# Ordering of the clipped input coefficients between the Vector and GpSimd engines in the scan set-up

A Trainium2 kernel in raw Bass, reviewed for correctness before it was run.

## The reference

~~~python
import numpy as np
import jax
import jax.numpy as jnp
def _softmax(x, axis=-1):
    return jax.nn.softmax(x, axis=axis)
def _gelu(x):
    return jax.nn.gelu(x, approximate=True)
def _silu(x):
    return jax.nn.silu(x)
def _sigmoid(x):
    return jax.nn.sigmoid(x)
def _layernorm(x, axis=-1, eps=1e-05):
    m = jnp.mean(x, axis=axis, keepdims=True)
    v = jnp.var(x, axis=axis, keepdims=True)
    return (x - m) / jnp.sqrt(v + eps)
def _scatter_add(tgt, idx, src, axis=0):
    return tgt.at[idx].add(src)
def _segment_sum(src, seg, n):
    return jax.ops.segment_sum(src, seg, n)
kernel_name = 'mk_decoder_postln_d1_seqx_r4_83625c'
def setup_inputs(seed: int=0):
    np.random.seed(seed)
    _w = jnp.asarray
    def _rec_inputs():
        import jax
        import jax.numpy as jnp
        _rk = jax.random.key(seed)
        x = -0.0002928 + 1 * jax.random.normal(jax.random.fold_in(_rk, 1), (4, 512, 256), jnp.float32)
        _lenS = 512 - jax.random.randint(jax.random.fold_in(_rk, 7), (4,), 0, max(1, 512 // 4) + 1, jnp.int32)
        _lenS2 = 512 - jax.random.randint(jax.random.fold_in(_rk, 8), (4,), 0, max(1, 512 // 4) + 1, jnp.int32)
        _ctx_1024P = jax.random.normal(jax.random.fold_in(_rk, 11), (4, 16, 256), jnp.float32)
        _ctx_1024c = jax.random.dirichlet(jax.random.fold_in(_rk, 511), 0.3 * jnp.ones((16,), jnp.float32), (4, 512))
        _ctx_1024t = jnp.einsum('bsk,bkd->bsd', _ctx_1024c, _ctx_1024P)
        _ctx_1024t = _ctx_1024t * jax.lax.rsqrt(jnp.mean(jnp.square(_ctx_1024t)) + 1e-12) * 0.953939
        ctx_1024 = -1.39393e-06 + 0.999914 * (_ctx_1024t + 0.3 * jax.random.normal(jax.random.fold_in(_rk, 611), (4, 512, 256), jnp.float32))
        return (x, ctx_1024)
    x, ctx_1024 = _rec_inputs()
    def _L0_attn_setup():
        import jax, jax.numpy as jnp
        import numpy as np
        D_MODEL = 256
        D_STATE = 16
        D_CONV = 4
        EXPAND = 2
        D_INNER = EXPAND * D_MODEL
        DT_MIN, DT_MAX = (0.001, 0.1)
        BATCH, SEQ = (4, 512)
        def _silu(v):
            return v * jax.nn.sigmoid(v)
        key = jax.random.key(seed)
        ks = jax.random.split(key, 5)
        x = jax.random.normal(ks[0], (BATCH, SEQ, D_MODEL), jnp.float32)
        W_in = jax.random.normal(ks[1], (2 * D_INNER, D_MODEL), jnp.float32) / np.sqrt(D_MODEL)
        conv_w = jax.random.normal(ks[2], (D_INNER, D_CONV), jnp.float32) / np.sqrt(D_CONV)
        conv_b = jnp.zeros((D_INNER,), jnp.float32)
        W_xproj = jax.random.normal(ks[3], (2 * D_STATE + 1, D_INNER), jnp.float32) / np.sqrt(D_INNER)
        A_log = jnp.log(jnp.arange(1, D_STATE + 1, dtype=jnp.float32))
        D_param = jnp.ones((D_INNER,), jnp.float32)
        W_out = jax.random.normal(ks[4], (D_MODEL, D_INNER), jnp.float32) / np.sqrt(D_INNER)
        return dict(x=x, W_in=W_in, conv_w=conv_w, conv_b=conv_b, W_xproj=W_xproj, A_log=A_log, D_param=D_param, W_out=W_out)
    _L0_attn_all = _L0_attn_setup()
    _L0_attn_in = {k: v for k, v in _L0_attn_all.items() if k in ('W_in', 'conv_w', 'conv_b', 'W_xproj', 'A_log', 'D_param', 'W_out')}
    del _L0_attn_all
    def _L0_xattn_setup():
        import jax, jax.numpy as jnp
        import numpy as np
        EPS_BACKEND = 1e-06
        NORM_EPS = 1e-06
        NUM_HEADS = 4
        def _mlstm_forward(q, k, v, ig_kernel, ig_bias, fg_kernel, fg_bias, outnorm_weight):
            B, S, E = q.shape
            NH = ig_bias.shape[0]
            DH = E // NH
            gate_input = jnp.concatenate([q, k, v], axis=-1)
            igate = gate_input @ ig_kernel + ig_bias
            fgate = gate_input @ fg_kernel + fg_bias
            qh = q.reshape(B, S, NH, DH).transpose(0, 2, 1, 3)
            kh = k.reshape(B, S, NH, DH).transpose(0, 2, 1, 3)
            vh = v.reshape(B, S, NH, DH).transpose(0, 2, 1, 3)
            ig = igate.transpose(0, 2, 1)
            fg = fgate.transpose(0, 2, 1)
            log_fg = jax.nn.log_sigmoid(fg)
            cums = jnp.concatenate([jnp.zeros((B, NH, 1), log_fg.dtype), jnp.cumsum(log_fg, axis=-1)], axis=-1)
            fg_mat = cums[..., :, None] - cums[..., None, :]
            mask = jnp.tril(jnp.ones((S + 1, S + 1), bool))
            fg_mat = jnp.where(mask, fg_mat, -jnp.inf)[..., 1:, 1:]
            log_D = fg_mat + ig[..., None, :]
            max_log_D = jnp.max(log_D, axis=-1, keepdims=True)
            D = jnp.exp(log_D - max_log_D)
            qk = jnp.einsum('bnsd,bntd->bnst', qh, kh) / jnp.sqrt(jnp.float32(DH))
            C = qk * D
            normalizer = jnp.maximum(jnp.abs(C.sum(-1, keepdims=True)), jnp.exp(-max_log_D))
            h = jnp.einsum('bnst,bntd->bnsd', C / (normalizer + EPS_BACKEND), vh)
            h = h.transpose(0, 2, 1, 3)
            mean = h.mean(-1, keepdims=True)
            var = h.var(-1, keepdims=True)
            hn = (h - mean) * jax.lax.rsqrt(var + NORM_EPS) * outnorm_weight
            return hn.reshape(B, S, E)
        key = jax.random.key(seed)
        ks = jax.random.split(key, 8)
        B, S, E, NH = (2, 512, 256, NUM_HEADS)
        DH = E // NH
        q = jax.random.normal(ks[0], (B, S, E), jnp.float32)
        k = jax.random.normal(ks[1], (B, S, E), jnp.float32)
        v = jax.random.normal(ks[2], (B, S, E), jnp.float32)
        ig_kernel = jax.random.normal(ks[3], (3 * E, NH), jnp.float32) * 0.02
        fg_kernel = jax.random.normal(ks[4], (3 * E, NH), jnp.float32) * 0.02
        ig_bias = jax.random.normal(ks[5], (NH,), jnp.float32) * 0.1
        fg_bias = jnp.linspace(3.0, 6.0, NH, dtype=jnp.float32)
        outnorm_weight = jnp.ones((NH, DH), jnp.float32)
        return {'q': q, 'k': k, 'v': v, 'ig_kernel': ig_kernel, 'ig_bias': ig_bias, 'fg_kernel': fg_kernel, 'fg_bias': fg_bias, 'outnorm_weight': outnorm_weight}
    _L0_xattn_all = _L0_xattn_setup()
    _L0_xattn_in = {k: v for k, v in _L0_xattn_all.items() if k in ('ig_kernel', 'ig_bias', 'fg_kernel', 'fg_bias', 'outnorm_weight')}
    del _L0_xattn_all
    def _L0_ffn_setup():
        import jax, jax.numpy as jnp
        import numpy as np
        E = 8
        JITTER = 0.01
        def _sparse_mixer_routing(logits):
            top_vals, top_idx = jax.lax.top_k(logits, 2)
            eidx = jnp.arange(logits.shape[-1])
            def _multiplier(thr, base_logits, idx):
                factor = jnp.maximum(jnp.abs(logits), thr)
                mask = (thr - logits) / factor > 2.0 * JITTER
                probs = jax.nn.softmax(jnp.where(mask, -jnp.inf, base_logits), axis=-1)
                return jnp.take_along_axis(probs, idx, axis=-1)
            mult1 = _multiplier(top_vals[:, :1], logits, top_idx[:, :1])
            scat = jnp.where(eidx[None, :] == top_idx[:, :1], -jnp.inf, logits)
            mult2 = _multiplier(top_vals[:, 1:2], scat, top_idx[:, 1:2])
            return (jnp.concatenate([mult1, mult2], axis=-1), top_idx)
        key = jax.random.key(seed)
        ks = jax.random.split(key, 5)
        H, F = (256, 1024)
        scale = 0.02
        return {'hidden_states': jax.random.normal(ks[0], (1, 512, H), jnp.float32), 'gate_w': jax.random.normal(ks[1], (H, E), jnp.float32) * scale, 'w1': jax.random.normal(ks[2], (E, H, F), jnp.float32) * scale, 'w2': jax.random.normal(ks[3], (E, F, H), jnp.float32) * scale, 'w3': jax.random.normal(ks[4], (E, H, F), jnp.float32) * scale}
    _L0_ffn_all = _L0_ffn_setup()
    _L0_ffn_in = {k: v for k, v in _L0_ffn_all.items() if k in ('gate_w', 'w1', 'w2', 'w3')}
    del _L0_ffn_all
    return {'x': x, 'ctx_1024': ctx_1024, 'L0_attn_W_in': _L0_attn_in['W_in'], 'L0_attn_conv_w': _L0_attn_in['conv_w'], 'L0_attn_conv_b': _L0_attn_in['conv_b'], 'L0_attn_W_xproj': _L0_attn_in['W_xproj'], 'L0_attn_A_log': _L0_attn_in['A_log'], 'L0_attn_D_param': _L0_attn_in['D_param'], 'L0_attn_W_out': _L0_attn_in['W_out'], 'L0_xattn_ig_kernel': _L0_xattn_in['ig_kernel'], 'L0_xattn_ig_bias': _L0_xattn_in['ig_bias'], 'L0_xattn_fg_kernel': _L0_xattn_in['fg_kernel'], 'L0_xattn_fg_bias': _L0_xattn_in['fg_bias'], 'L0_xattn_outnorm_weight': _L0_xattn_in['outnorm_weight'], 'L0_ffn_gate_w': _L0_ffn_in['gate_w'], 'L0_ffn_w1': _L0_ffn_in['w1'], 'L0_ffn_w2': _L0_ffn_in['w2'], 'L0_ffn_w3': _L0_ffn_in['w3']}
def reference(x, ctx_1024, L0_attn_W_in, L0_attn_conv_w, L0_attn_conv_b, L0_attn_W_xproj, L0_attn_A_log, L0_attn_D_param, L0_attn_W_out, L0_xattn_ig_kernel, L0_xattn_ig_bias, L0_xattn_fg_kernel, L0_xattn_fg_bias, L0_xattn_outnorm_weight, L0_ffn_gate_w, L0_ffn_w1, L0_ffn_w2, L0_ffn_w3):
    import jax
    import jax.numpy as jnp
    def _L0_attn_ref(x, W_in, conv_w, conv_b, W_xproj, A_log, D_param, W_out):
        import jax, jax.numpy as jnp
        import numpy as np
        D_MODEL = 256
        D_STATE = 16
        D_CONV = 4
        EXPAND = 2
        D_INNER = EXPAND * D_MODEL
        DT_MIN, DT_MAX = (0.001, 0.1)
        BATCH, SEQ = (4, 512)
        def _silu(v):
            return v * jax.nn.sigmoid(v)
        b, l, d = x.shape
        xz = x @ W_in.T
        x_proj, z = jnp.split(xz, 2, axis=-1)
        xp = jnp.pad(x_proj, ((0, 0), (D_CONV - 1, 0), (0, 0)))
        x_conv = conv_b + sum((xp[:, k:k + l, :] * conv_w[:, k] for k in range(D_CONV)))
        x_conv = _silu(x_conv)
        x_dbl = x_conv @ W_xproj.T
        Bmat = x_dbl[..., :D_STATE]
        Cmat = x_dbl[..., D_STATE:2 * D_STATE]
        dt = jnp.clip(jax.nn.softplus(x_dbl[..., -1]), DT_MIN, DT_MAX)
        A = -jnp.exp(A_log)
        def step(h, inp):
            x_t, dt_t, B_t, C_t = inp
            dt_A = jnp.clip(dt_t[:, None] * A, -20.0, 0.0)
            A_bar = jnp.exp(dt_A)[:, None, :]
            B_bar = jnp.clip(dt_t[:, None] * B_t, -10.0, 10.0)[:, None, :]
            h = jnp.clip(A_bar * h + B_bar * x_t[:, :, None], -100.0, 100.0)
            y_t = jnp.einsum('bds,bs->bd', h, C_t)
            return (h, y_t)
        h0 = jnp.zeros((b, D_INNER, D_STATE), x.dtype)
        xs = (jnp.swapaxes(x_conv, 0, 1), jnp.swapaxes(dt, 0, 1), jnp.swapaxes(Bmat, 0, 1), jnp.swapaxes(Cmat, 0, 1))
        _, ys = jax.lax.scan(step, h0, xs)
        y = jnp.swapaxes(ys, 0, 1)
        y = y * _silu(z) + x_conv * D_param
        return y @ W_out.T
    def _L0_xattn_ref(q, k, v, ig_kernel, ig_bias, fg_kernel, fg_bias, outnorm_weight):
        import jax, jax.numpy as jnp
        import numpy as np
        EPS_BACKEND = 1e-06
        NORM_EPS = 1e-06
        NUM_HEADS = 4
        def _mlstm_forward(q, k, v, ig_kernel, ig_bias, fg_kernel, fg_bias, outnorm_weight):
            B, S, E = q.shape
            NH = ig_bias.shape[0]
            DH = E // NH
            gate_input = jnp.concatenate([q, k, v], axis=-1)
            igate = gate_input @ ig_kernel + ig_bias
            fgate = gate_input @ fg_kernel + fg_bias
            qh = q.reshape(B, S, NH, DH).transpose(0, 2, 1, 3)
            kh = k.reshape(B, S, NH, DH).transpose(0, 2, 1, 3)
            vh = v.reshape(B, S, NH, DH).transpose(0, 2, 1, 3)
            ig = igate.transpose(0, 2, 1)
            fg = fgate.transpose(0, 2, 1)
            log_fg = jax.nn.log_sigmoid(fg)
            cums = jnp.concatenate([jnp.zeros((B, NH, 1), log_fg.dtype), jnp.cumsum(log_fg, axis=-1)], axis=-1)
            fg_mat = cums[..., :, None] - cums[..., None, :]
            mask = jnp.tril(jnp.ones((S + 1, S + 1), bool))
            fg_mat = jnp.where(mask, fg_mat, -jnp.inf)[..., 1:, 1:]
            log_D = fg_mat + ig[..., None, :]
            max_log_D = jnp.max(log_D, axis=-1, keepdims=True)
            D = jnp.exp(log_D - max_log_D)
            qk = jnp.einsum('bnsd,bntd->bnst', qh, kh) / jnp.sqrt(jnp.float32(DH))
            C = qk * D
            normalizer = jnp.maximum(jnp.abs(C.sum(-1, keepdims=True)), jnp.exp(-max_log_D))
            h = jnp.einsum('bnst,bntd->bnsd', C / (normalizer + EPS_BACKEND), vh)
            h = h.transpose(0, 2, 1, 3)
            mean = h.mean(-1, keepdims=True)
            var = h.var(-1, keepdims=True)
            hn = (h - mean) * jax.lax.rsqrt(var + NORM_EPS) * outnorm_weight
            return hn.reshape(B, S, E)
        return _mlstm_forward(q, k, v, ig_kernel, ig_bias, fg_kernel, fg_bias, outnorm_weight)
    def _L0_ffn_ref(hidden_states, gate_w, w1, w2, w3):
        import jax, jax.numpy as jnp
        import numpy as np
        E = 8
        JITTER = 0.01
        def _sparse_mixer_routing(logits):
            top_vals, top_idx = jax.lax.top_k(logits, 2)
            eidx = jnp.arange(logits.shape[-1])
            def _multiplier(thr, base_logits, idx):
                factor = jnp.maximum(jnp.abs(logits), thr)
                mask = (thr - logits) / factor > 2.0 * JITTER
                probs = jax.nn.softmax(jnp.where(mask, -jnp.inf, base_logits), axis=-1)
                return jnp.take_along_axis(probs, idx, axis=-1)
            mult1 = _multiplier(top_vals[:, :1], logits, top_idx[:, :1])
            scat = jnp.where(eidx[None, :] == top_idx[:, :1], -jnp.inf, logits)
            mult2 = _multiplier(top_vals[:, 1:2], scat, top_idx[:, 1:2])
            return (jnp.concatenate([mult1, mult2], axis=-1), top_idx)
        B, S, H = hidden_states.shape
        x = hidden_states.reshape(-1, H)
        logits = x @ gate_w
        mult, sel = _sparse_mixer_routing(logits)
        w = jnp.sum(mult[:, :, None] * (sel[:, :, None] == jnp.arange(E)[None, None, :]), axis=1)
        h = jax.nn.silu(jnp.einsum('th,ehf->etf', x, w1)) * jnp.einsum('th,ehf->etf', x, w3)
        out = jnp.einsum('etf,efh,te->th', h, w2, w)
        return out.reshape(B, S, H)
    x = _layernorm(x + _L0_attn_ref(x, L0_attn_W_in, L0_attn_conv_w, L0_attn_conv_b, L0_attn_W_xproj, L0_attn_A_log, L0_attn_D_param, L0_attn_W_out), axis=-1)
    x = _layernorm(x + _L0_xattn_ref(x, ctx_1024, ctx_1024, L0_xattn_ig_kernel, L0_xattn_ig_bias, L0_xattn_fg_kernel, L0_xattn_fg_bias, L0_xattn_outnorm_weight), axis=-1)
    x = _layernorm(x + _L0_ffn_ref(x, L0_ffn_gate_w, L0_ffn_w1, L0_ffn_w2, L0_ffn_w3), axis=-1)
    return x
_drawn_inputs = setup_inputs
def setup_inputs(seed=0):
    import zlib
    import numpy as np
    out = dict(_drawn_inputs(seed))
    spreads = {'L0_attn_conv_b': (0.0, 0.1),
     'L0_attn_D_param': (1.0, 0.2),
     'L0_xattn_outnorm_weight': (1.0, 0.2)}
    factors = {}
    for name, (base, spread) in spreads.items():
        noise = np.random.default_rng([zlib.crc32(name.encode()), seed]).standard_normal(out[name].shape)
        drawn = base * np.exp(spread * noise) if base else spread * noise
        out[name] = jnp.asarray(drawn.astype(out[name].dtype))
    for name, factor in factors.items():
        out[name] = (out[name] * factor).astype(out[name].dtype)
    return out
~~~

## The kernel before

This version failed with a data race:

~~~text
RaceCondition: Single-core race (core 0)
READ(region2) without proper synchronization with prior op WRITE(region2) which is DVE instruction #81, but this READ is only synchronized with DVE instructions through #79.
Prior Instruction I-3436 : DVE TensorScalarPtr wait:S[dve_step]>=49 out=[dt.float32@region2_set+2064:[[8256, 128], [1, 256]]] in=[dt.float32@region2_set+2064:[[8256, 128], [1, 256]], -10, 10] op0=AluOpType.max reverse0=False op1=AluOpType.min reverse1=False apply_transpose=False is_tensor_scalar_addr=False is_scalar_tensor_tensor=False is_tensor_tensor_scan=False negate_second_output=False  update:S[dve_step]++1
Current Instruction I-504 :  PL TensorTensor wait:S[cumexp_done]>=3 out=[dt.float32@region2_set+6800:[[8256, 128], [32, 16], [1, 16]]] in=[dt.float32@region2_set+6800:[[8256, 128], [32, 16], [1, 16]], dt.float32@region2_set+2064:[[8256, 128], [1, 256]]] op=AluOpType.mult  update:S[factors_done]++1
~~~

Parts that the change does not touch are left out, as marked.

~~~python
from contextlib import ExitStack
import concourse.bass as bass
from concourse import mybir
F32 = mybir.dt.float32
F32R = mybir.dt.float32r
BF16 = mybir.dt.bfloat16
I32 = mybir.dt.int32
ALU = mybir.AluOpType
ACT = mybir.ActivationFunctionType
AX_X = mybir.AxisListType.X
RMAX = bass.bass_isa.ReduceOp.max
P = 128
B, S, D = 4, 512, 256
T = B * S
NQ = S // P
NT = T // P
KD = D // P
DI = 2 * D
NJ = DI // P
NS, NSP = 16, 32
TAPS = 4
NX = 2 * NS + 1
CH = 32
NC = P // CH
H = 4
DH = D // H
DV = DH + 1
E, F = 8, 1024
HALF = F // 2
NB = (2 * T + E * (P - 1)) // P + 1
NB += NB % 2
REGION = T + P
ROW = D + 4
WCOLS = 2 * KD * F + (F // P) * D
SURE = 2 * T // P // 2
DT_MIN, DT_MAX = 0.001, 0.1
CLIP = 100.0
JITTER2 = 0.02
BIG = 3.0e38
HORNER = 10
GATES_LAST = (B - 1) * NJ
UNITS = tuple((NQ * b, NQ) for b in range(B - 1)) + ((NT - NQ, NQ - 1), (NT - 1, 1))
TURN_AT = {NQ * (b + 2): b for b in range(B - 2)}
RANK_AT = {i + 2: b for i, b in TURN_AT.items()}
KEEP = 4
LO_PARTS = 12
LONG = 2
BUSY = (4, 6, 4, 6)
CBUFS = 6
KW_POOL = 3
STATE_LIMIT, DECAY_LIMIT = 99.0, 80.0
def decoder_kernel(nc, x, xT, ctx, ctxT, w_inT, conv_w, conv_b, w_xT, a_log, d_param, w_outT, gate_k, gate_b,
                   outnorm, router_w, w_exp, out):
    slots = nc.dram_tensor("slots", [(E * REGION) + P, ROW], F32).ap()
    total = nc.dram_tensor("total", [T + P, D], F32).ap()
    yscan = nc.dram_tensor("scan_out", [P, B, NJ, S], F32).ap()
    coef = nc.dram_tensor("scan_coef", [S, 3 * B * NS], F32).ap()
    with ExitStack() as stack:
        def sb(name, cols, dt=F32):
            return stack.enter_context(nc.sbuf_tensor(name, [P, cols], dt))
        def sem(name):
            return stack.enter_context(nc.semaphore(name))
# ... lines 63 to 65 left out
        with ExitStack() as early:
            region1, region2, region3, region4 = (
                early.enter_context(nc.sbuf_tensor(f"region{k + 1}", [P, n], F32))[:, :] for k, n in enumerate((n1, n2, n3, n4)))
        with nc.sbuf_tensor("under_wstage", [P, n1 + n2 + n3], F32), nc.sbuf_tensor("wstage", [P, WCOLS], F32) as raw:
# ... lines 70 to 98 left out
        vabs = carve(region2, at, (NT, NSP))
        bbar = carve(region2, at, (NT, NS))
        behind = carve(region2, at, (P,))
        ediff = carve(region2, at, (NC - 1, NT, NS))
# ... lines 103 to 122 left out
        tot_at = NJ * T - 2 * NQ * H * DV
        assert max(at[0], late) <= tot_at, at
        tot = carve(region3, [tot_at], (2, NQ, H, DV))
        at = [0]
# ... lines 127 to 256 left out
        bank = [stack.enter_context(nc.psum_tensor(f"bank{k}", [P, 512], F32)) for k in range(8)]
# ... lines 258 to 297 left out
        plan("R", 6)
        def plan_front(i):
            if i % NQ == 0:
                plan(("H", i // NQ), 2)
            plan(("nm", i), 5)
            plan(("sA", i), (6, 0)[i % 2])
            plan(("sB", i), (7, 1)[i % 2])
        def halves(u):
            first, n = UNITS[u]
            return [range(i, min(i + 2, first + n)) for i in range(first, first + n, 2)]
        def plan_turn2(u):
            for o in range(len(halves(u))):
                plan(("x2t", u, o), 3 if u < B - 2 else 6 + o)
        plan_front(0)
        for i in range(NT):
            if i + 1 < NT:
                plan_front(i + 1)
            if i in TURN_AT:
                plan_turn2(TURN_AT[i])
            if i in RANK_AT:
                plan(("rk", RANK_AT[i]), 2)
            plan(("num", i), 4)
            if i in TURN_AT:
                plan(("lg", TURN_AT[i]), 2)
        plan_turn2(B - 2)
        plan(("lg", B - 2), 2)
        plan(("rk", B - 2), 2)
        for u in range(B - 1, len(UNITS)):
            plan_turn2(u)
            plan(("lg", u), 2 + u - (B - 1))
        plan(("rk", B - 1), 2)
        WPARTS = 6
        WPART = WCOLS // WPARTS
        SPLIT_HI, SPLIT_LO = 0, 6
        ACT_PART = 2 * WCOLS // 3
        def hi_of(off):
            return wslot(off)[:, 0:WCOLS]
        def lo_of(off):
            return wslot(off)[:, WCOLS:2 * WCOLS]
        filled = [sem(f"bank{k}_filled") for k in range(8)]
        drained = [sem(f"bank{k}_drained") for k in range(8)]
        ld_conv, ld_x, ld_small, ld_ctx = (sem(f"{n}_loaded") for n in ("conv", "x", "small", "ctx"))
        ld_win, ld_xT = [sem(f"win{n}_loaded") for n in range(2)], [sem(f"xT{b}_loaded") for b in range(B)]
        consts_done = sem("consts_done")
        pool_step, dve_step, act_step = sem("pool_step"), sem("dve_step"), sem("act_step")
        tap_done, conv_done, xc_done = sem("tap_done"), sem("conv_done"), sem("xc_done")
        zs_done = sem("zs_done")
        vmin_done, exp_done, dtA_done = sem("vmin_done"), sem("exp_done"), sem("dtA_done")
        aneg_done = sem("aneg_done")
        cumexp_done = sem("cumexp_done")
        la_done, ra_done, factors_done, guard_in = (sem(n) for n in ("la_done", "ra_done", "factors_done", "guard_in_done"))
        guard_done, guard_red, bad_done, scan_checked = (sem(n) for n in ("guard_done", "guard_reduced", "bad_done", "scan_checked"))
        hst_done, mt_done, y_copied, gated = sem("hst_done"), sem("mt_done"), sem("y_copied"), sem("gated")
        x1_done, gk_done, mneg_done, pads_known = sem("x1_done"), sem("gk_done"), sem("mneg_done"), sem("pads_known")
        gabs_done, gexp_done, lf_done, a_done, mrow_done, z_done, args_done, fac_done = (sem(n) for n in (
            "gabs_done", "gln_done", "lf_done", "a_done", "mrow_done", "zsel_done", "args_done", "fac_done"))
        vones_done, kw_done, kw_first = sem("vones_done"), sem("kw_done"), sem("kw_first_done")
        prob_done, heads_done, resid_done, x2_done = (sem(n) for n in ("prob_done", "heads_done", "resid_done", "x2_done"))
        var_done, rs_done = sem("var_done"), sem("rs_done")
        scale2_done = sem("norm2_scale_done")
        picks_done, rexp_in, rexp_done, row_done, scattered = (sem(n) for n in (
            "picks_done", "router_exp_in", "router_exp_done", "row_done", "scattered"))
        tables_done, events_done, padded = sem("tables_done"), sem("events_done"), sem("padded")
        fb_dma, fb_step, fb_gate, fb_out = (sem(f"fallback_{n}") for n in ("dma", "step", "gate", "out"))
        w_loaded, w_hi, w_ready, w_again, w_step = (sem(n) for n in ("w_loaded", "w_hi", "w_ready", "w_again", "w_step"))
        w_lo, w_part, w_rest, pool_gate, act_gate = (sem(n) for n in ("w_lo", "w_part", "w_rest", "pool_gate", "act_gate"))
        xg_loaded = [sem(f"xg{s}_loaded") for s in range(2)]
        (xg_turned, xgh_done, xgT_done, meta_step, meta_done, up_done, sil_done, mid_done, turned, hTh_done, hTl_done, y_done,
         rid_done, yout_done) = (sem(n) for n in (
             "xg_turned", "xgh_done", "xgT_done", "meta_step", "meta_done", "up_done", "silu_done", "mid_done", "h_turned",
             "hTh_done", "hTl_done", "y_done", "rid_done", "yout_done"))
        y_sent = [sem(f"y{s}_sent") for s in range(2)]
        total_set = sem("total_set")
        y_back = [sem(f"yback{b}_loaded") for b in range(B)]
        shift_done, fin_done, out_done = sem("shift_done"), sem("fin_done"), sem("out_done")
        def wait_filled(eng, item):
            k, n = place[item]
            eng.wait_ge(filled[k], n + 1)
        def wait_drained(eng, item):
            k, n = place[item]
            eng.wait_ge(drained[k], n + 1)
        def drain(item, ins):
            ins.then_inc(drained[place[item][0]], 1)
        def ps(item):
            return bank[place[item][0]]
        def bc(ap, axis, shape):
            return ap.unsqueeze(axis).to_broadcast(shape)
        block = stack.enter_context(nc.Block())
        @block.sync
        def _(sp):
            w_in, xk = w_inT.rearrange("(k p) m -> p k m", p=P), xT.rearrange("(k p) t -> p k t", p=P)
            def input_of(b):
                part = slice(b * S, (b + 1) * S)
                sp.dma_start(xcol[:, :, part], xk[:, :, part]).then_inc(ld_xT[b], 16)
            sp.dma_start(winT[:, :, 0:DI], w_in[:, :, 0:DI]).then_inc(ld_win[0], 16)
            input_of(0)
            sp.dma_start(winT[:, :, DI:], w_in[:, :, DI:]).then_inc(ld_win[1], 16)
            input_of(1)
            sp.dma_start(convw, conv_w.rearrange("(j p) k -> p j k", p=P)).then_inc(ld_conv, 16)
# ... lines 397 to 458 left out
        def scan_step_by_step(pool):
# ... lines 460 to 464 left out
            dst = coef.rearrange("(q p) (w b n) -> w b p q n", p=P, w=3, b=B)
            for w, src in enumerate((abar[:, :, 0:NS], bbar, xdbl[:, :, NS:2 * NS])):
                for b in range(B):
                    pool.dma_start(dst[w, b], src.rearrange("p (q b) n -> p b q n", b=B)[:, b]).then_inc(fb_dma, 16)
# ... lines 469 to 481 left out
            with pool.Fori(0, S // per) as it:
# ... lines 483 to 485 left out
                for s in range(per):
# ... lines 487 to 497 left out
                    pool.sem_inc(fb_gate, 1)
                    step(pool.tensor_scalar(fb_h, fb_h, CLIP, -CLIP, ALU.min, ALU.max))
                    step(pool.tensor_tensor(fb_t, fb_h, bc(c[:, 2], 2, full), ALU.mult))
                    for w in (8, 4):
# ... lines 502 to 508 left out
            pool.dma_start(yx[:, 0:B, :], yscan.rearrange("p b j t -> p b (j t)")).then_inc(fb_out, 16)
            pool.wait_ge(fb_out, 16 * (S // per + 1))
        @block.gpsimd
        def _(pool):
            count = [0]
            def link(ins):
                count[0] += 1
                ins.then_inc(pool_step, 1)
                pool.wait_ge(pool_step, count[0])
            def keep(ap, pattern, base, cm, op=ALU.is_ge, fill=0.0, out=None):
                link(pool.affine_select(out=out if out is not None else ap, in_=ap, pattern=pattern, compare_op=op,
                                        fill=fill, base=base, channel_multiplier=cm))
            link(pool.memset(ident[:, :], 0.0))
            keep(ident[:, :], [[-1, P]], 0, 1, ALU.not_equal, 1.0)
            link(pool.memset(ones[:, :], 1.0))
            keep(ones[:, :], [[1, P]], 0, -1, out=tri[:, :])
            keep(tri[:, :].rearrange("p (c t) -> p c t", t=CH), [[-CH, NC], [0, CH]], 0, 1,
                 out=tri32[:, :].rearrange("p (c t) -> p c t", t=CH))
            keep(ones[:, :], [[-1, P]], -1, 1, out=behind)
            keep(behind.rearrange("p (c t) -> p c t", t=CH), [[CH, NC], [0, CH]], CH - 1, -1,
                 out=rest[:, :].rearrange("p (c t) -> p c t", t=CH))
            for r in range(NC - 1):
                keep(tri[:, :], [[0, P]], -CH * (r + 1), 1, out=since[:, r * P:(r + 1) * P])
            keep(ones[:, 0:NC - 1], [[-CH, NC - 1]], 0, 1, out=mask_la[:, :])
            keep(mask_la[:, :], [[CH, NC - 1]], CH - 1, -1)
            keep(ones[:, 0:NC - 1], [[-CH, NC - 1]], -CH, 1, out=mask_ra[:, :])
            link(pool.memset(ones16[:, :], 1.0))
            keep(ones16[:, :], [[1, P]], 0, -1, ALU.is_gt, out=before16[:, :])
            link(pool.memset(never16[:, :], 0.0))
            keep(never16[:, :], [[-1, P]], 0, 1, ALU.not_equal, -1.0e30)
            link(pool.memset(neghalf, -0.5))
            link(pool.iota(eid[:, :], [[1, E]], base=0, channel_multiplier=0, allow_small_or_imprecise_dtypes=True))
            link(pool.iota(eoff[:, :], [[REGION, E]], base=0, channel_multiplier=0, allow_small_or_imprecise_dtypes=True))
            link(pool.iota(tokid[:, :], [[P, NT]], base=0, channel_multiplier=1, allow_small_or_imprecise_dtypes=True))
            link(pool.iota(steps128[:, :], [[P, NT]], base=0, channel_multiplier=0, allow_small_or_imprecise_dtypes=True))
            link(pool.iota(blkid[:, :], [[1, NB + 2]], base=0, channel_multiplier=0, allow_small_or_imprecise_dtypes=True))
            link(pool.memset(zero[:, :], 0.0))
            link(pool.memset(padrow[:, :], 0.0))
            link(pool.iota(padrow[:, D:D + 1], [[0, 1]], base=T, channel_multiplier=1, allow_small_or_imprecise_dtypes=True))
            link(pool.memset(padrow[:, D + 1:D + 2], -1.0))
            for t in (dtA, abar, vabs, la, ra, lb, rb, rc, wt):
                link(pool.memset(t, 0.0))
            link(pool.memset(atleast[:, 1:E], 0.0))
            pool.memset(atleast[:, 0:1], -1.0).then_inc(consts_done, 1)
            link(pool.memset(headneg[0][:, :], 0.0))
            for n in range(3):
                for b in range(B):
                    keep(headneg[max(n - 1, 0) if b == 0 else n][:, :], [[-1, H]], -(NSP * b + (2 - n) * H), 1, ALU.not_equal,
                         -1.0, out=headneg[n][:, :])
            for t, other, ready in ((wt, bbar, 3), (lb, bbar, 5), (rb, xdbl[:, :, NS:2 * NS], 6), (rc, xdbl[:, :, NS:2 * NS], 7)):
                pool.wait_ge(cumexp_done, ready)
                pool.tensor_tensor(t[:, :, 0:NS], t[:, :, 0:NS], other, ALU.mult).then_inc(factors_done, 1)
            pool.wait_ge(guard_done, 1)
            pool.partition_all_reduce(guardall, guard, P, RMAX).then_inc(guard_red, 1)
            pool.wait_ge(bad_done, 1)
            with pool.If(pool.value_load(bad[0:1, 0:1], min_val=0, max_val=1) > 0):
                scan_step_by_step(pool)
            pool.sem_inc(scan_checked, 1)
            asked = [0]
            def rsqrt(n, at=0):
                asked[0] += 1
                pool.wait_ge(var_done, asked[0])
                pool.tensor_tensor(rsy[:, at:at + n], rsv[:, at:at + n], neghalf.to_broadcast([P, n]), ALU.pow).then_inc(rs_done, 1)
            for b in range(B):
                if b == B - 1:
                    pool.wait_ge(gated, NJ * B)
                    link(pool.memset(hs, 0.0))
                rsqrt(NQ)
            for item in (("laT", 0), ("laT", 1), ("raT", 0), ("raT", 1)):
                wait_filled(pool, item)
            wait_drained(pool, "cumD")
            pool.memset(vaug[:, :, :, DH:DV], 1.0).then_inc(vones_done, 1)
            pool.wait_ge(fac_done, 1)
            pool.wait_ge(ld_ctx, 16 * (1 + H))
            pairs = [(s, c) for c in range(1, NQ) for s in range(c)]
            for n, (s, c) in enumerate(pairs[0:KW_POOL]):
                ins = pool.tensor_tensor(kw[:, n], vaug[:, s, :, 0:DH], bc(fac[:, NQ - 1 + n, 0, :], 2, [P, H, DH]), ALU.mult)
            ins.then_inc(kw_first, 1)
            def head_weights(u):
                pool.wait_ge(heads_done, u + 1)
                first, n = UNITS[u]
                rows = hbuf[:, first % NQ:first % NQ + n].rearrange("p q h d -> p q (h d)")
                here = xtok[:, first:first + n, 0:D]
                link(pool.tensor_tensor(rows, rows, bc(onw[:, :], 1, [P, n, D]), ALU.mult))
                pool.tensor_tensor(here, here, rows, ALU.add).then_inc(resid_done, 1)
            def scatter(tiles, g):
                pool.wait_ge(row_done, g + 1)
                for i in tiles:
                    for k in range(2):
                        pool.indirect_dma_start(
                            out=slots, out_offset=bass.IndirectOffsetOnAxis(ap=pos[:, k, i:i + 1], axis=0),
                            in_=xtok[:, i, :], in_offset=None).then_inc(scattered, 16)
            def low_weights(first, n):
                for k in range(first, first + n):
                    part = slice(k * WPART, (k + 1) * WPART)
                    pool.tensor_tensor(lo_of(slot_at[0])[:, part], wstage[:, part], hi_of(slot_at[0]).bitcast(F32)[:, part],
                                       ALU.subtract).then_inc(w_lo, 1)
            rsqrt(NQ * H)
            head_weights(0)
# ... lines 608 to 651 left out
            def next_off(g):
                return pool.value_load(tab_noff[0:1, bass.ds(g, 1)], min_val=0, max_val=max(slot_at))
            def next_high(g):
                event, off = event_of(g), next_off(g)
# ... lines 656 to 709 left out
        def _(act):
# ... lines 711 to 754 left out
            act.activation(ediff[:, 0:2], ps("cumB")[:, :].rearrange("p (r i n) -> p r i n", r=2, n=NS),
                           ACT.Exp).then_inc(cumexp_done, 1)
            wait_filled(act, "cumC")
            act.activation(ediff[:, 2], cum("cumC", 0), ACT.Exp).then_inc(cumexp_done, 1)
            act.activation(wt[:, :, 0:NS], cum("cumC", 1), ACT.Exp).then_inc(cumexp_done, 1)
            wait_filled(act, "cumD")
            act.activation(la[:, :, 3 * NS:4 * NS], cum("cumD", 0), ACT.Exp).then_inc(cumexp_done, 1)
            drain("cumD", act.activation(dec, ps("cumD")[:, 256:256 + NQ], ACT.Exp))
            wait_filled(act, "cumA")
            act.activation(lb[:, :, 0:NS], cum("cumA", 0), ACT.Exp, scale=-1.0).then_inc(cumexp_done, 1)
            act.activation(rb[:, :, 0:NS], cum("cumA", 0), ACT.Exp).then_inc(cumexp_done, 1)
            act.activation(rc[:, :, 0:NS], cum("cumA", 1), ACT.Exp).then_inc(cumexp_done, 1)
            for item, dst in (("abT", hst[:, 0]), (("raT", 0), raT[:, 0]), (("raT", 1), raT[:, 1]), ("lbT", lbT), ("rbT", rbT),
                              ("gcT", gcT), (("laT", 0), laT[:, 0]), (("laT", 1), laT[:, 1])):
# ... lines 769 to 821 left out
            def norm2_turned(u):
                for o, tiles in enumerate(halves(u)):
                    wait_filled(act, ("x2t", u, o))
                    if u and o == 0:
                        wait_filled(act, ("lg", min(u - 1, B - 2)))
                    n, q = len(tiles), tiles[0] % NQ
                    drain(("x2t", u, o), act.copy(x2c[:, q:q + n], ps(("x2t", u, o))[:, 0:n * D].rearrange(
# ... lines 829 to 910 left out
            def next_high(g):
                event = act.value_load(tab_event[0:1, bass.ds(g, 1)], min_val=1, max_val=E - 1)
                off = act.value_load(tab_noff[0:1, bass.ds(g, 1)], min_val=0, max_val=max(slot_at))
                if not isinstance(g, int) or g:
                    act.wait_ge(y_done, g)
# ... lines 916 to 941 left out
        def _(dve):
            count = [0]
            def link(ins):
                count[0] += 1
                ins.then_inc(dve_step, 1)
                dve.wait_ge(dve_step, count[0])
            def note(ins, s, value):
                ins.then_inc(s, 1)
                dve.wait_ge(s, value)
            def convolve(n):
                j = n % NJ
                src, dst = ps(("xp", n)), cbuf[:, n % CBUFS]
                dve.wait_ge(tap_done, n + 1)
                for late in range(1, TAPS):
                    k = TAPS - 1 - late
                    ins = dve.scalar_tensor_tensor(dst[:, late:S], src[:, 0:S - late], convw[:, j, k:k + 1], dst[:, late:S],
                                                   ALU.mult, ALU.add)
                    if k:
                        link(ins)
                note(ins, conv_done, n + 1)
                dve.sem_inc(drained[place[("xp", n)][0]], 1)
            def scan_inputs(b):
                wait_filled(dve, ("xd", b))
                drain(("xd", b), dve.tensor_copy(xdbl.rearrange("p (q b) n -> p b q n", b=B)[:, b],
                                                 ps(("xd", b))[:, 0:NQ * NX].rearrange("p (q n) -> p q n", n=NX)))
            def largest_input(b):
                for q in range(NQ):
                    wait_drained(dve, ("xt", NQ * b + q))
                    ins = dve.tensor_reduce(xmax[:, B * q + b:B * q + b + 1], xct(b, q), AX_X, ALU.max,
                                            apply_absolute_value=True)
                return ins
            dve.wait_ge(ld_conv, 16 * 3)
            for n in range(B * NJ):
                convolve(n)
                if n % NJ == 2 and n > NJ:
                    scan_inputs(n // NJ - 1)
                    if n < (B - 1) * NJ:
                        link(largest_input(n // NJ - 1))
            dve.wait_ge(consts_done, 1)
            link(largest_input(B - 2))
            scan_inputs(B - 1)
            for b in range(B):
                wait_drained(dve, ("xd", b))
            note(dve.tensor_scalar(horner, xdbl[:, :, 2 * NS], -2.0, None, ALU.min), vmin_done, 1)
            dve.wait_ge(exp_done, 2)
            link(dve.tensor_scalar(aneg, aneg, -1.0, None, ALU.mult))
            link(dve.tensor_scalar(horner, expv, (-1.0) ** (HORNER + 1) / HORNER, None, ALU.mult))
            for k in range(HORNER - 1, 0, -1):
                link(dve.scalar_tensor_tensor(horner, horner, (-1.0) ** (k + 1) / k, expv, ALU.add, ALU.mult))
            link(dve.tensor_scalar(dtv, horner, DT_MIN, DT_MAX, ALU.max, ALU.min))
            full = [P, NT, NS]
            link(dve.tensor_tensor(dtA[:, :, 0:NS], bc(dtv, 2, full), bc(aneg, 1, full), ALU.mult))
            note(dve.tensor_scalar(dtA[:, :, 0:NS], dtA[:, :, 0:NS], -20.0, 0.0, ALU.max, ALU.min), dtA_done, 1)
            link(dve.tensor_tensor(bbar, xdbl[:, :, 0:NS], bc(dtv, 2, full), ALU.mult))
            link(dve.tensor_scalar(bbar, bbar, -10.0, 10.0, ALU.max, ALU.min))
            cmat = xdbl[:, :, NS:2 * NS]
            link(dve.scalar_tensor_tensor(vabs[:, :, 0:NS], bbar, -1.0, bbar, ALU.mult, ALU.max))
            link(largest_input(B - 1))
            note(dve.tensor_tensor(vabs[:, :, 0:NS], vabs[:, :, 0:NS], bc(xmax, 2, full), ALU.mult), guard_in, 1)
            dve.wait_ge(cumexp_done, 2)
            dve.sem_inc(drained[place["cumB"][0]], 1)
            for r in range(NC - 1):
                ins = dve.scalar_tensor_tensor(ra[:, :, r * NS:(r + 1) * NS], ediff[:, r], mask_ra[:, r:r + 1],
                                               cmat, ALU.mult, ALU.mult)
            note(ins, ra_done, 1)
            dve.wait_ge(cumexp_done, 4)
            dve.sem_inc(drained[place["cumC"][0]], 1)
            for r in range(NC - 1):
                ins = dve.scalar_tensor_tensor(la[:, :, r * NS:(r + 1) * NS], la[:, :, 3 * NS:4 * NS], mask_la[:, r:r + 1],
                                               bbar, ALU.mult, ALU.mult)
            link(ins)
            note(dve.memset(la[:, :, 3 * NS:4 * NS], 0.0), la_done, 1)
            wait_filled(dve, "cumA")
            link(dve.tensor_reduce(guard[:, 1:2], ps("cumA")[:, 0:256], AX_X, ALU.min, negate=True))
            dve.wait_ge(cumexp_done, 7)
            dve.sem_inc(drained[place["cumA"][0]], 1)
            wait_drained(dve, "abT")
            wait_filled(dve, "vbT")
            drain("vbT", dve.tensor_tensor_scan(hst[:, 1], hst[:, 0], ps("vbT")[:, :], 0.0, ALU.mult, ALU.add))
            wait_drained(dve, "vbT")
            note(dve.tensor_reduce(guard[:, 0:1], hst[:, 1], AX_X, ALU.max), guard_done, 1)
            wait_drained(dve, "cumD")
            for q in range(NQ - 1):
                wait_filled(dve, ("S", q))
                if q == 0:
                    ins = dve.tensor_copy(hst[:, 0], ps(("S", 0))[:, :])
                else:
                    ins = dve.scalar_tensor_tensor(hst[:, q], hst[:, q - 1], dec[:, q:q + 1], ps(("S", q))[:, :],
                                                   ALU.mult, ALU.add)
                drain(("S", q), ins)
                wait_drained(dve, ("S", q))
            dve.sem_inc(hst_done, 1)
            dve.wait_ge(guard_red, 1)
            link(dve.tensor_scalar(guardall[:, 0:1], guardall[:, 0:1], STATE_LIMIT, None, ALU.is_lt))
            link(dve.scalar_tensor_tensor(guardall[:, 0:1], guardall[:, 1:2], DECAY_LIMIT, guardall[:, 0:1],
                                          ALU.is_lt, ALU.mult))
            note(dve.tensor_scalar(bad[:, :], guardall[:, 0:1], -1.0, 1.0, ALU.mult, ALU.add), bad_done, 1)
            def mix(b):
                m1 = ps(("M1", b))[:, :].rearrange("p (q t) -> p q t", t=P)
                mt = mts[:, b % 2]
                wait_filled(dve, ("M1", b))
                if b >= 2:
                    wait_filled(dve, ("y", b - 2, NJ - 1))
                drain(("M1", b), dve.tensor_tensor(mt, m1, bc(tri32[:, :], 1, [P, NQ, P]), ALU.mult))
# ... lines 1046 to 1048 left out
            def gate(b):
                for j in range(NJ):
                    part = slice(b * S, (b + 1) * S)
                    wait_drained(dve, ("y", b, j))
                    link(dve.tensor_tensor(zs[:, j, part], zs[:, j, part], ybuf(b, j), ALU.mult))
                    note(dve.scalar_tensor_tensor(zs[:, j, part], xc[:, j, part], dpar[:, j:j + 1], zs[:, j, part],
                                                  ALU.mult, ALU.add), gated, NJ * b + j + 1)
            asked = [0]
# ... lines 1057 to 1079 left out
            def norm1(b):
# ... lines 1081 to 1094 left out
                for half in range(2):
                    note(norm_apply(first + 2 * half, 2, 2 * half, asked_as), x1_done, 2 * b + half + 1)
            dve.wait_ge(ld_x, 32)
            dve.wait_ge(ld_small, 16 * 6)
# ... lines 1099 to 1120 left out
            wait_drained(dve, "g3")
            note(dve.scalar_tensor_tensor(lfa, gt[:, :, H:2 * H], -1.0, gt[:, :, H:2 * H], ALU.mult, ALU.max), gabs_done, 1)
            dve.wait_ge(gexp_done, 1)
            link(dve.scalar_tensor_tensor(lfb, gt[:, :, H:2 * H], 0.0, lfa, ALU.min, ALU.subtract))
            lf4 = lfb.rearrange("p (b q) h -> p b q h", b=B)
            for q in range(1, NQ):
# ... lines 1127 to 1132 left out
            for r in range(3):
                ins = dve.tensor_copy(apad[:, :, r * H:(r + 1) * H].rearrange("p (q b) h -> p b q h", b=B),
                                      av.rearrange("p (b q) h -> p b q h", b=B))
            note(ins, a_done, 1)
            wait_filled(dve, "aT")
            note(dve.tensor_tensor_scan(mrow, ps("aT")[:, :], zero[:, :].to_broadcast([P, S]), -BIG, ALU.max, ALU.add), mrow_done, 1)
            dve.sem_inc(drained[place["aT"][0]], 1)
            note(dve.tensor_tensor(zsel, bc(ident[:, :], 1, [P, NQ, P]), bc(mrow[:, P - 1:S:P], 2, [P, NQ, P]), ALU.mult),
                 z_done, 1)
            wait_drained(dve, "mT")
# ... lines 1143 to 1154 left out
            for q in range(NQ):
                cq = cumS.rearrange("p (b q) h -> p b q h", b=B)[:, :, q, :]
                ins = dve.scalar_tensor_tensor(emx.rearrange("p (b q) h -> p b q h", b=B)[:, :, q, :], cq, -1.0,
                                               mS[:, q, :, 0:H], ALU.mult, ALU.subtract)
            note(ins, args_done, 1)
            dve.tensor_reduce(lastpart[:, :], headneg[0][:, :], AX_X, ALU.add)
            link(dve.tensor_reduce(notfirst[:, :], headneg[1][:, :], AX_X, ALU.add))
# ... lines 1162 to 1201 left out
            def head_stats(u):
# ... lines 1203 to 1206 left out
                for i in range(first, first + n):
                    wait_drained(dve, ("num", i))
                link(dve.scalar_tensor_tensor(dn, tt[:, :, :, DH], -1.0, tt[:, :, :, DH], ALU.mult, ALU.max))
                link(dve.tensor_tensor(dn, dn, emx[:, first:first + n, :], ALU.max))
                link(dve.tensor_scalar(dn, dn, 1e-6, None, ALU.add))
                dve.scalar_tensor_tensor(dn, dn, 1e-6, dn, ALU.mult, ALU.mult)
# ... lines 1213 to 1229 left out
            def head_weights(u):
# ... lines 1231 to 1234 left out
                link(dve.tensor_tensor(rows, rows, bc(onw[:, :], 1, [P, n, D]), ALU.mult))
                note(dve.tensor_tensor(here, here, rows, ALU.add), resid_done, u + 1)
            def norm2_stats(u):
                first, n = UNITS[u]
# ... lines 1239 to 1254 left out
            def pick(k):
                full, values = [P, NQ, E], lg2[:, k]
                link(dve.tensor_reduce(top[:, k], values, AX_X, ALU.max))
                link(dve.tensor_tensor(cand, values, bc(top[:, k], 2, full), ALU.not_equal))
                link(dve.scalar_tensor_tensor(cand, cand, float(E), bc(eid[:, :], 1, full), ALU.mult, ALU.add))
                link(dve.tensor_reduce(chosen[:, k], cand, AX_X, ALU.min))
                link(dve.tensor_tensor(hot[:, k], bc(chosen[:, k], 2, full), bc(eid[:, :], 1, full), ALU.is_equal))
            def route_first(g):
                tiles = slice(NQ * g, NQ * (g + 1))
                dve.scalar_tensor_tensor(labs, lg2[:, 0], -1.0, lg2[:, 0], ALU.mult, ALU.max)
                pick(0)
                dve.tensor_copy(xtok[:, tiles, D + 1], chosen[:, 0])
                link(dve.scalar_tensor_tensor(lg2[:, 1], hot[:, 0], -BIG, lg2[:, 0], ALU.mult, ALU.add))
            def route_second(g):
                tiles = slice(NQ * g, NQ * (g + 1))
                pick(1)
                note(dve.tensor_tensor(picks[:, tiles, :], hot[:, 0], hot[:, 1], ALU.add), picks_done, g + 1)
            def route_gates(g):
                full = [P, 2, NQ, E]
                tops = bc(top, 3, full)
                dve.tensor_tensor(gap, tops, bc(lg2[:, 0], 1, full), ALU.subtract)
                link(dve.tensor_tensor(far, tops, bc(labs, 1, full), ALU.max))
                link(dve.scalar_tensor_tensor(far, far, JITTER2, gap, ALU.mult, ALU.is_lt))
                link(dve.tensor_tensor(gap, lg2, tops, ALU.subtract))
                dve.scalar_tensor_tensor(expo, far, -1.0e30, gap, ALU.mult, ALU.add).then_inc(rexp_in, 1)
            def route_place(g):
# ... lines 1281 to 1292 left out
                link(dve.reciprocal(sums, sums))
                note(dve.tensor_copy(xtok[:, tiles, D + 2:D + 4], sums.rearrange("p k i -> p i k")), row_done, g + 1)
            dve.wait_ge(consts_done, 1)
            weights(0)
# ... lines 1297 to 1352 left out
            link(dve.scalar_tensor_tensor(sblk[:, :], blkid[:, :], float(P), sblk[:, :], ALU.mult, ALU.add))
            link(dve.tensor_scalar(sblk[:, :], sblk[:, :], float(E * REGION), None, ALU.min))
            dve.tensor_copy(tab_slot[:, :], sblk[:, :])
            dve.tensor_reduce(eblk[:, :], cmpb, AX_X, ALU.add)
            link(dve.tensor_tensor(cmpe, cmpb[:, 0:NB, :], bc(hasblk[:, :], 1, [P, NB, E]), ALU.mult))
            dve.tensor_scalar(ringg[:, 0:1], cumev[:, E - 1:E], -1.0, None, ALU.add)
            link(dve.tensor_reduce(evblk[:, :], cmpe, AX_X, ALU.add))
            link(dve.tensor_scalar(evblk[:, :], evblk[:, :], ringg[:, 0:1], None, ALU.min))
            dve.tensor_copy(tab_event[:, :], evblk[:, :])
            dve.tensor_copy(ringf[:, 0:1], evblk[:, 0:1])
# ... lines 1363 to 1369 left out
            link(dve.tensor_scalar(ringg[:, 1:2], ringg[:, 0:1], 2.0, -2.0, ALU.mult, ALU.add))
            note(dve.tensor_copy(tab_n[:, :], ringg[:, 0:3]), tables_done, 1)
            link(dve.tensor_scalar(tab_noff[:, :], tab_event[:, :], 1, None, ALU.bitwise_and))
            dve.tensor_scalar(tab_noff[:, :], tab_noff[:, :], float(slot_at[0] - slot_at[1]), float(slot_at[1]),
# ... lines 1374 to 1377 left out
            link(dve.tensor_reduce(ringf[:, 0:E + 2], cmp2, AX_X, ALU.add))
            link(dve.tensor_scalar(ringf[:, 0:E + 2], ringf[:, 0:E + 2], float(E - 1), None, ALU.min))
            note(dve.tensor_copy(tab_ev[:, :], ringf[:, 0:E + 2]), events_done, 1)
            def row_meta(g, s):
                m = meta[:, s]
# ... lines 1383 to 1448 left out
        def _(pe):
# ... lines 1450 to 1780 left out
            THREE = ((0, 0), (0, 1), (1, 0))
# ... lines 1782 to 1823 left out
            def offset_of(event):
                return ((event & 1) * (slot_at[1] - slot_at[0]) + slot_at[0]).with_bounds(min_val=0, max_val=max(slot_at))
            def pair(p):
                off = None
# ... lines 1828 to 1857 left out
_INS = ["x", "xT", "ctx", "ctxT", "w_inT", "conv_w", "conv_b", "w_xT", "a_log", "d_param", "w_outT", "gate_k", "gate_b",
        "outnorm", "router_w", "w_exp"]
def kernel(**inputs):
# ... lines 1861 to 1879 left out
    for name in _INS:
        v = np.ascontiguousarray(laid[name])
        arrays[f"in_{name}"] = v
        args.append(nc.dram_tensor(f"in_{name}", v.shape, mybir.dt.from_np(v.dtype), kind="ExternalInput").ap())
    args.append(nc.dram_tensor("out", (T, D), F32, kind="ExternalOutput").ap())
# ... lines 1885 to 1888 left out
~~~

## The change

The Vector engine computes `bbar` after it has released `dtA`, so the chain that GpSimd waits on through `cumexp_done` need not cover the last write of `bbar`. The change adds a semaphore `bbar_done` that rises when the clip of `bbar` completes. GpSimd waits for it once, before the four factor multiplications. The Vector engine waits on the same semaphore, in place of its step counter, before it reads `bbar` back.

~~~diff
--- before.py
+++ after.py
@@ -343,9 +343,9 @@
         tap_done, conv_done, xc_done = sem("tap_done"), sem("conv_done"), sem("xc_done")
         zs_done = sem("zs_done")
         vmin_done, exp_done, dtA_done = sem("vmin_done"), sem("exp_done"), sem("dtA_done")
         aneg_done = sem("aneg_done")
-        cumexp_done = sem("cumexp_done")
+        bbar_done, cumexp_done = sem("bbar_done"), sem("cumexp_done")
         la_done, ra_done, factors_done, guard_in = (sem(n) for n in ("la_done", "ra_done", "factors_done", "guard_in_done"))
         guard_done, guard_red, bad_done, scan_checked = (sem(n) for n in ("guard_done", "guard_reduced", "bad_done", "scan_checked"))
         hst_done, mt_done, y_copied, gated = sem("hst_done"), sem("mt_done"), sem("y_copied"), sem("gated")
         x1_done, gk_done, mneg_done, pads_known = sem("x1_done"), sem("gk_done"), sem("mneg_done"), sem("pads_known")
@@ -554,8 +554,9 @@
             for n in range(3):
                 for b in range(B):
                     keep(headneg[max(n - 1, 0) if b == 0 else n][:, :], [[-1, H]], -(NSP * b + (2 - n) * H), 1, ALU.not_equal,
                          -1.0, out=headneg[n][:, :])
+            pool.wait_ge(bbar_done, 1)
             for t, other, ready in ((wt, bbar, 3), (lb, bbar, 5), (rb, xdbl[:, :, NS:2 * NS], 6), (rc, xdbl[:, :, NS:2 * NS], 7)):
                 pool.wait_ge(cumexp_done, ready)
                 pool.tensor_tensor(t[:, :, 0:NS], t[:, :, 0:NS], other, ALU.mult).then_inc(factors_done, 1)
             pool.wait_ge(guard_done, 1)
@@ -992,9 +993,9 @@
             full = [P, NT, NS]
             link(dve.tensor_tensor(dtA[:, :, 0:NS], bc(dtv, 2, full), bc(aneg, 1, full), ALU.mult))
             note(dve.tensor_scalar(dtA[:, :, 0:NS], dtA[:, :, 0:NS], -20.0, 0.0, ALU.max, ALU.min), dtA_done, 1)
             link(dve.tensor_tensor(bbar, xdbl[:, :, 0:NS], bc(dtv, 2, full), ALU.mult))
-            link(dve.tensor_scalar(bbar, bbar, -10.0, 10.0, ALU.max, ALU.min))
+            note(dve.tensor_scalar(bbar, bbar, -10.0, 10.0, ALU.max, ALU.min), bbar_done, 1)
             cmat = xdbl[:, :, NS:2 * NS]
             link(dve.scalar_tensor_tensor(vabs[:, :, 0:NS], bbar, -1.0, bbar, ALU.mult, ALU.max))
             link(largest_input(B - 1))
             note(dve.tensor_tensor(vabs[:, :, 0:NS], vabs[:, :, 0:NS], bc(xmax, 2, full), ALU.mult), guard_in, 1)
~~~

## The check

The check is the build for the chip, then a run in the instruction-level simulator with its race detector on. The run must end, and the outputs must be finite and agree with the reference within bounds. The ways it can end:

A. it passes
B. a data race: two accesses to the same memory (SBUF, PSUM or DRAM) that nothing orders, a PSUM bank conflict among them
C. a semaphore race: a wait that different increments can meet, or an increment or clear that is not ordered with a wait and can change what the wait sees
D. deadlock or hang: instructions wait on each other for ever, whether the build finds the cycle, the simulator stops, or the run times out
E. NaN or inf turns up in an output or on the way
F. wrong values: finite, but they differ from the reference by more than the check allows
G. a read of memory that was never written or still holds another tile's data, or an access out of bounds
H. the build refuses the kernel: no space, an operand or instruction that the hardware rules do not allow, or a check of the builder such as low-precision accumulation
I. the chip stops the program with an error

## The review, before the run

**The reported race.** The Vector engine writes `bbar` twice: the product with `dtv`, then the clip to ±10. GpSimd reads it for `wt` and `lb`. Before, the only path from Vector to GpSimd ran through `dtA_done`, then the cumulative sums and exponentials, to `cumexp_done`. That covers #79, the `dtA` clip, but not #80 and #81.

The clip now carries `bbar_done`, and `pool.wait_ge(bbar_done, 1)` stands before the loop. The increment sits on the writing instruction, so it fires at completion. The product before it is linked, so both writes are covered. The single wait precedes both `bbar` readers.

**Counts.** `bbar_done` has one increment, in straight-line code, and two waits for 1. No other increment can meet those waits.

`link` keeps its own `count`. Replacing one `link` by `note` drops one increment and one count together, so later `dve_step` waits shift consistently. In the code shown, `dve_step` appears only inside the Vector `link`.

**Vector's own reads.** `note` waits on `bbar_done` before the `vabs` instruction. The reads of `bbar` for `vabs` and, later, `la` stay ordered.

**Deadlock.** The clip needs `consts_done`, which GpSimd raises before the new wait. It also needs `exp_done`, and the `xd` banks drained by the Vector engine. Between `dtA_done` and the clip the Vector engine waits only on itself.

GpSimd already had to wait for `cumexp_done` ≥ 3, which depends on `dtA_done`. The new wait adds only two short Vector instructions to that dependence. `largest_input(B - 1)`, which waits on transposes, comes after the clip and cannot hold it back.

**The other operands of the loop.**
- ScalarE raises `cumexp_done` in this order: `ediff[:, 0:2]` 1, `ediff[:, 2]` 2, `wt` 3, `la` 4, `lb` 5, `rb` 6, `rc` 7. The loop's 3, 5, 6 and 7 match.
- `rb` and `rc` read `xdbl`. Its last write, `scan_inputs(B - 1)`, is followed by waits on the `xd` drains and precedes `dtA_done`, so the old chain covers it.
- The zero padding of `wt`, `lb`, `rb` and `rc` is GpSimd's own linked memset, before `consts_done`.

**Other readers of `bbar`.** The fallback DMAs are issued by GpSimd after the new wait. TensorE's guard input is `vabs`, released by `guard_in` after the clip. No other visible reader of `bbar` relied on `dtA_done`.

**Layout.** Nothing moves. `vabs` takes 16·32 floats, 2048 bytes, so `bbar` starts 2048 bytes after it. That fits the reported offset 2064, which counts floats, if `vabs` begins at 1552, 512 floats earlier. `behind` and `ediff` follow without overlap.

**Semaphore budget.** The block shown declares about 122 semaphores with the new one. The Trainium overview gives 256 per NeuronCore, so one more should fit.

**Later code, which the failed run did not check.**
- The three `la` products read `la[:, :, 48:64]`. The last is linked before the memset of those columns, and Vector order covers the earlier two.
- `hst[:, 0]` is overwritten only after the scan and the guard reduction have been waited for.
- `guard[:, 1:2]` is linked before `guard_done`.
- Reuse of `region2` depends partly on lines left out. The change does not touch those orders.

**Least trusted place.** `dve.tensor_reduce(guard[:, 1:2], ps("cumA")[:, 0:256], ...)` waits only for `cumA` to be filled. ScalarE reads the same bank for `lb`, `rb` and `rc` with the same condition, and nothing orders the two engines. The skill's PSUM page says simultaneous reads of one bank and quadrant by these engines collide on the chip. The drain afterwards is right, since it waits for `cumexp_done` ≥ 7. Whether the check flags two unordered reads cannot be read from the code. The change neither causes nor removes this overlap.

**Numerics.** No arithmetic changes. The clip, the factors and the guard are as before.

Chances: A 0.71, B 0.16, C 0.02, D 0.03, E 0.01, F 0.03, G 0.02, H 0.01, I 0.01.

Forecast: A.

## The result

The version failed with a data race.

~~~text
PsumBankConflict: PSUM bank conflict (core 0): DVE READ(bank0) and the earlier Activation READ(bank0) both use PSUM bank 0, partitions 0-31, and nothing orders them: the earlier instruction is Activation instruction #75 and engine DVE is only synchronized with Activation instructions through #71. Two engines may not access one 2048-byte PSUM bank within the same 32-partition quadrant at the same time, reads included and whether or not their bytes overlap (here partitions 0-127 on Activation and 0-127 on DVE): the bank is one single-ported RAM per partition and the hardware does not arbitrate. On trn2 the NEFF runs to completion and NRT reports TRAINIUM_NC_ERROR_TYPE_PSUM_COLLISION (NRT_EXEC_COMPLETED_WITH_ERR, code 1004), a colliding read can return corrupted data and a colliding Activation or DVE write is mostly dropped; measured for every pairing of a PE write, an Activation read or write and a DVE read or write in one block, clean across quadrants and across banks. Order the two with a semaphore wait, or put them on different banks. (neuron-cc's scheduler fences such pairs, in a pass concourse does not run; Tile serializes the accesses to each PSUM bank.)
Prior Instruction I-2221 : ACT Activation out=[dt.float32@region2_set+6288:[[8256, 128], [32, 16], [1, 16]]] in=[dt.float32@bank0_set+256:[[512, 128], [1, 256]], 0, 1, 0] func=ActivationFunctionType.Exp  update:S[cumexp_done]++1
Current Instruction I-3467 : DVE TensorReduce wait:S[bank0_filled]>=9 out=[dt.float32@small_set+65:[[997, 128], [1, 1]]] in=[dt.float32@bank0_set:[[512, 128], [1, 256]]] op=AluOpType.min axis=AxisListType.X negate=True  update:S[dve_step]++1
  Fi
~~~

## The repair

A later version passed the same check. Against the failing version:

~~~diff
--- before.py
+++ after.py
@@ -1006,21 +1006,20 @@
                                                cmat, ALU.mult, ALU.mult)
             note(ins, ra_done, 1)
             dve.wait_ge(cumexp_done, 4)
             dve.sem_inc(drained[place["cumC"][0]], 1)
             for r in range(NC - 1):
                 ins = dve.scalar_tensor_tensor(la[:, :, r * NS:(r + 1) * NS], la[:, :, 3 * NS:4 * NS], mask_la[:, r:r + 1],
                                                bbar, ALU.mult, ALU.mult)
             link(ins)
             note(dve.memset(la[:, :, 3 * NS:4 * NS], 0.0), la_done, 1)
-            wait_filled(dve, "cumA")
+            dve.wait_ge(cumexp_done, 7)
             link(dve.tensor_reduce(guard[:, 1:2], ps("cumA")[:, 0:256], AX_X, ALU.min, negate=True))
-            dve.wait_ge(cumexp_done, 7)
             dve.sem_inc(drained[place["cumA"][0]], 1)
             wait_drained(dve, "abT")
             wait_filled(dve, "vbT")
             drain("vbT", dve.tensor_tensor_scan(hst[:, 1], hst[:, 0], ps("vbT")[:, :], 0.0, ALU.mult, ALU.add))
             wait_drained(dve, "vbT")
             note(dve.tensor_reduce(guard[:, 0:1], hst[:, 1], AX_X, ALU.max), guard_done, 1)
             wait_drained(dve, "cumD")
             for q in range(NQ - 1):
                 wait_filled(dve, ("S", q))
~~~

## Why

The fault is in the Vector engine's block, in three lines that the `bbar_done` change did not touch:

`wait_filled(dve, "cumA")`
`link(dve.tensor_reduce(guard[:, 1:2], ps("cumA")[:, 0:256], AX_X, ALU.min, negate=True))`
`dve.wait_ge(cumexp_done, 7)`

`cumA` lies in bank 0, and two engines read it. ScalarE executes `wait_filled(act, "cumA")` and then three exponentials out of that bank, into `lb`, `rb` and `rc`. Each increments `cumexp_done`, to 5, 6 and 7. The Vector engine takes the minimum over `ps("cumA")[:, 0:256]` for the guard.

Both engines are released by the same event, the filling of the bank. The wait that would order Vector behind ScalarE, `cumexp_done` ≥ 7, stands after the reduction. There it comes too late for the reduction and protects the following `dve.sem_inc(drained[place["cumA"][0]], 1)`, which lets TensorE reuse the bank.

The numbers in the message agree. Before the reduction, Vector's last wait on `cumexp_done` is `dve.wait_ge(cumexp_done, 4)`, which the `la` exponential satisfies. ScalarE then runs `dec`, `lb`, `rb` and `rc`. If `rc` is #75, counting back gives `rb` #74, `lb` #73, `dec` #72 and `la` #71. That is the "only synchronized with Activation instructions through #71" of the report.

The prior instruction reads `bank0_set+256` with scale 1, which fits `rc` and `cum("cumA", 1)`. The helper `cum` is left out, so this match is by offset and order. The Vector read starts at `bank0_set` and covers 256 columns, so these two reads share no byte. They conflict because the rule goes by bank and quadrant. By the same ordering `lb` and `rb` were unordered too. The report, as far as it is printed, names one pair.

The missing order was already in the earlier version. Its run stopped at the race on `bbar`, so the later fault was not reported. The `bbar_done` change did its own work: the `bbar` report did not return, and the passing version, a diff on this one, still contains it.

The repair puts `dve.wait_ge(cumexp_done, 7)` in front of the reduction, in place of `wait_filled(dve, "cumA")`. All seven increments shown are attached to ScalarE activations, so the value 7 means that `lb`, `rb` and `rc` have finished reading. Dropping the fill wait is safe, because ScalarE waited for `cumA` to be filled before `lb`, so 7 implies filled.

The drain stays right. `link` waits for the reduction to complete, and only then does `sem_inc` release the bank, with both readers finished. This is a true ordering, not a silenced check. The diff removes two lines and adds one, all for this exchange of waits, and contains nothing else.

The evidence does not settle whether the two reads would overlap in time on a chip. No run there is shown.

## On a chip

It can do harm: the Trainium skill's PSUM page says that ScalarE and VectorE reads of one bank and quadrant at the same time raise a collision error (status 1004) and mostly return wrong data, disjoint columns included. That could corrupt the guard minimum or the factors `lb`, `rb` and `rc`. Whether the two reads meet in time depends on the engines' pace, and no chip run is shown.

## The review in hindsight

The review found the right line and the right mechanism, then forecast A with 0.16 on B. Under its least trusted place it says that the reduction "waits only for `cumA` to be filled" and that "nothing orders the two engines". Both statements are correct and already amount to the fault.

The step that went wrong is to leave the matter at "Whether the check flags two unordered reads cannot be read from the code." The code alone does not say, but the PSUM page that the review itself cites counts reads against reads as a collision, and ending B of the check names a PSUM bank conflict among the data races. Together they gave good reason to expect this pair to be flagged.

The next sentence, "The change neither causes nor removes this overlap", is true but gave no ground for a pass. The previous run had stopped at the `bbar` race, so it had not cleared this place, and the review had noted as much under "Later code, which the failed run did not check."

The wait for 7 standing one line below the reduction, with 4 as the last `cumexp_done` wait above it, left the suspicion open. The analysis of `bbar_done` itself was right.

## What to carry to other kernels

When a repair clears one reported race, treat everything the stopped run did not clear as unchecked, and look there for the next unordered pair. For each PSUM bank list every reader as well as every writer: two engines released by the same fill that touch the same 32-partition quadrant of the bank need a wait between them, even for two reads of different columns. A wait placed after an access can protect the reuse of the bank but does not order that access against the other reader.
